# A change to a kernel

A Trainium2 kernel in raw Bass. Each change is traced through the code before it is run; then its result is given, and at the end why.

## The inputs

From the reference program:

~~~python
kernel_name = 'mk_prb_d1_jaxref_r4_421ae0'
_drawn_inputs = setup_inputs
def setup_inputs(seed: int=0):
    np.random.seed(seed)
    _w = jnp.asarray
    def _L0_attn_setup():
        import jax, jax.numpy as jnp
        import numpy as np
        D_MODEL = 256
        N_HEADS = 16
        HEAD_DIM = D_MODEL // N_HEADS
        BUCKET = 64
        key = jax.random.key(seed)
        k1, k2, k3 = jax.random.split(key, 3)
        B, T = (4, 1024)
        x = jax.random.normal(k1, (B, T, D_MODEL), dtype=jnp.float32)
        W_qkv = jax.random.normal(k2, (3 * D_MODEL, D_MODEL), dtype=jnp.float32) * D_MODEL ** (-0.5)
        W_out = jax.random.normal(k3, (D_MODEL, D_MODEL), dtype=jnp.float32) * D_MODEL ** (-0.5)
        return {'x': x, 'W_qkv': W_qkv, 'W_out': W_out}
    _L0_attn_in = _L0_attn_setup()
    def _L0_ffn_setup():
        import jax, jax.numpy as jnp
        import numpy as np
        BLOCK = 16
        _GRID = jnp.array([0.0, 0.5, 1.0, 1.5, 2.0, 3.0, 4.0, 6.0], dtype=jnp.float32)
        _MID = jnp.array([0.25, 0.75, 1.25, 1.75, 2.5, 3.5, 5.0], dtype=jnp.float32)
        def fp4_quant_dequant(x):
            shape = x.shape
            xb = x.reshape(shape[:-1] + (shape[-1] // BLOCK, BLOCK))
            scale = jnp.max(jnp.abs(xb), axis=-1, keepdims=True) / 6.0
            scale = jnp.maximum(scale, jnp.float32(1e-12))
            xn = xb / scale
            idx = jnp.searchsorted(_MID, jnp.abs(xn))
            q = _GRID[idx] * jnp.sign(xn) * scale
            return q.reshape(shape)
        def fp4_linear(x, w):
            xq = fp4_quant_dequant(x)
            wq = fp4_quant_dequant(w)
            return jnp.einsum('bsk,nk->bsn', xq, wq)
        key = jax.random.key(seed)
        k1, k2, k3, k4 = jax.random.split(key, 4)
        H, I = (256, 704)
        x = jax.random.normal(k1, (4, 1024, H), dtype=jnp.float32)
        w_gate = jax.random.normal(k2, (I, H), dtype=jnp.float32) * 0.02
        w_up = jax.random.normal(k3, (I, H), dtype=jnp.float32) * 0.02
        w_down = jax.random.normal(k4, (H, I), dtype=jnp.float32) * 0.02
        return {'x': x, 'w_gate': w_gate, 'w_up': w_up, 'w_down': w_down}
    _L0_ffn_in = _L0_ffn_setup()
    _d = {'L0_attn_x': _L0_attn_in['x'], 'L0_attn_W_qkv': _L0_attn_in['W_qkv'], 'L0_attn_W_out': _L0_attn_in['W_out'], 'L0_ffn_w_gate': _L0_ffn_in['w_gate'], 'L0_ffn_w_up': _L0_ffn_in['w_up'], 'L0_ffn_w_down': _L0_ffn_in['w_down']}
    _x0 = _d['L0_attn_x']
    _d['L0_attn_x'] = jax.random.normal(jax.random.fold_in(jax.random.key(seed), 1), (8, 2048, 256), dtype=_x0.dtype)
    del _x0
    return _d
def setup_inputs(seed=0):
    import zlib
    import numpy as np
    out = dict(_drawn_inputs(seed))
    spreads = {}
    factors = {}
    for name, (base, spread) in spreads.items():
        noise = np.random.default_rng([zlib.crc32(name.encode()), seed]).standard_normal(out[name].shape)
        drawn = base * np.exp(spread * noise) if base else spread * noise
        out[name] = jnp.asarray(drawn.astype(out[name].dtype))
    for name, factor in factors.items():
        out[name] = (out[name] * factor).astype(out[name].dtype)
    return out
~~~

## The kernel

This version passes the check below. Parts that the changes do not touch are left out, as marked.

~~~python
import concourse.bass as bass
from concourse import mybir
from contextlib import ExitStack
def linear_attention_fp4_ffn_block(nc, x, wqkv_t, wout_t, wgate, wup, wdown, out):
    fp32, fp16, bf16, i32, u16 = mybir.dt.float32, mybir.dt.float16, mybir.dt.bfloat16, mybir.dt.int32, mybir.dt.uint16
    ALU = mybir.AluOpType
    ACT = mybir.ActivationFunctionType
    AX = mybir.AxisListType
    ABSMAX = bass.bass_isa.ReduceOp.absmax
    P = 128
    NTOK, D = x.shape
    NT = NTOK // P
    NP = NT // 2
    HEADS, HD = 16, 16
    BUCKET = 64
    SEQ = 2048
    SEQ_TILES = SEQ // BUCKET
    KC = D // P
    HG = 2
    HH = HEADS // (2 * HG)
    VW = HH * HD
    HE = HD + 1
    CW = HH * HE
    SW = CW + HH
    F = wgate.shape[0]
    FH = F // 2
    BL = 16
    XB, FB = D // BL, F // BL
# ... lines 29 to 32 left out
    WP = F // WR
# ... lines 34 to 42 left out
    XCH = 8
    STORE_LAG = 3
    LOAD_LEAD = 4
    MATRICES = (("gate", WP, WR * D), ("up", WP, WR * D), ("down", P, KC * F))
    ctx = ExitStack()
    with ctx:
        def sb(name, shape, dt=fp32):
            return ctx.enter_context(nc.sbuf_tensor(name, shape, dt))
        def pb(name):
            return ctx.enter_context(nc.psum_tensor(name, [P, 512], fp32))
        def sem(name):
            return ctx.enter_context(nc.semaphore(name))
# ... lines 55 to 72 left out
        q_cols = sb("q_cols", [P, KC, 3 * F], fp16)
        wblk = sb("wblk", [P, 3, 4, WR * XB])
# ... lines 75 to 80 left out
        c_o = sb("c_o", [P, 1])
        c_d = sb("c_d", [P, 1])
        c_gu = sb("c_gu", [P, 1])
# ... lines 84 to 90 stand in the diff
        var_mul = sb("var_mul", [P, 1])
        var_add = sb("var_add", [P, 1])
        xring = sb("xring", [P, XCH, 2, D])
# ... lines 94 to 96 left out
        var_scaled = sb("var_scaled", [P, 2, 1])
        var_eps = sb("var_eps", [P, 2, 1])
# ... lines 99 to 104 stand in the diff
        qexp = sb("qexp", [P, 2, D])
        qt = sb("qt", [P, 2, D])
# ... lines 107 to 113 left out
        att_s = sb("att_s", [P, 2, 2, D], fp16)
# ... lines 115 to 117 left out
        xs_hi = sb("xs_hi", [P, 2 * XB], bf16)
        xs_lo = sb("xs_lo", [P, 2 * XB], fp16)
        xq_s = sb("xq_s", [P, 2, 2, D], fp16)
# ... lines 121 to 123 left out
        h = sb("h", [P, 2, F])
        hrow = sb("hrow", [P, 3, 1])
        hs_hi = sb("hs_hi", [P, 2 * FB], bf16)
        hs_lo = sb("hs_lo", [P, 2 * FB], fp16)
        c_row = sb("c_row", [P, 2, 1])
        hx_v = sb("hx_v", [P, F + D])
        hx_u = sb("hx_u", [P, F + D], fp16)
        hx_q = sb("hx_q", [P, F + D], u16)
# ... lines 132 to 137 stand in the diff
        outp = pb("outp")
        trp = pb("trp")
        prep_banks = [nump, outp, *unit[1]]
        tr32 = trp[:, 0:2 * P]
        tr16 = trp[:, 0:2 * P].bitcast(fp16)
        attp, downp = outp[:, 0:D], outp[:, D:2 * D]
        w_in = [sem(f"{name}_in") for name in ("gate", "up", "down", "qkv", "out")]
        x_in = sem("x_in")
# ... lines 146 to 152 stand in the diff
        mat_hi = [sem(f"{name}_hi") for name, _, _ in MATRICES]
        mat_lo = [sem(f"{name}_lo") for name, _, _ in MATRICES]
# ... lines 155 to 158 left out
        mean_done = sem("mean_done")
# ... lines 160 to 168 stand in the diff
        q_exp = sem("q_exp")
        kv_done = sem("kv_done")
        qt_tr = sem("qt_tr")
        qt_done = sem("qt_done")
# ... lines 173 to 176 left out
        att_hi = sem("att_hi")
# ... lines 178 to 183 stand in the diff
        tanh_done = sem("tanh_done")
# ... lines 185 to 187 left out
        sp_turn = sem("sp_turn")
        hqt_done = [sem(f"hqt_done{par}") for par in range(2)]
        c_row_done = sem("c_row_done")
        h_scaled = sem("h_scaled")
# ... lines 192 to 197 stand in the diff
            nth = per if nth is None else nth
            if isinstance(t, int):
                return 0 if t < 0 else NT * per if t >= NT else t * per + nth
            return t * per + nth
        def turned(t, par):
            return t * 8 + (16 - 8 * par)
        def begun(t):
            return not isinstance(t, int) or t >= 0
        def is_tile(t):
            return not isinstance(t, int) or 0 <= t < NT
# ... lines 208 to 211 left out
        def over_pairs(ap):
            return ap.rearrange("p (o c) -> p o c", o=1).broadcast_to([P, BL // 2, ap.shape[1]])
        block = ctx.enter_context(nc.Block())
        @block.sync
        def _(sp):
            for done, dst, src in ((w_in[3], raw_qkv, wqkv_t.rearrange("(c p) n -> p c n", p=P)),
                                   (w_in[4], raw_out, wout_t.rearrange("(c p) n -> p c n", p=P))):
                sp.dma_start(dst[:, :, :], src).then_inc(done, 16)
            for i in range(2):
                sp.dma_start(raw_gate[i:WP:2, :, :], wgate.rearrange("(o i b) k -> i b o k", o=WR, i=2)[i]).then_inc(w_in[0], 16)
            sp.dma_start(raw_down[:, :, :], wdown.rearrange("(c p) k -> p c k", p=P)).then_inc(w_in[2], 16)
            SP_N = SEQ_TILES // 2
            halves = [slice(s * BUCKET, (s + 1) * BUCKET) for s in range(2)]
            def load(q, n):
                i = q * SP_N + n
                if not isinstance(i, int) or i >= 1:
                    sp.wait_ge(x_in, i * 32)
                sp.sem_inc(sp_turn, 1)
                if not isinstance(i, int) or i >= XCH:
                    sp.wait_ge(x_out, (i - XCH + 1) * 32)
                sp.sem_inc(sp_turn, 1)
                for s in range(2):
                    sp.dma_start(xring[halves[s], n % XCH, :, :], x_dram[q, n, s]).then_inc(x_in, 16)
            def store(q, n):
                i = q * SP_N + n
# ... lines 237 to 250 stand in the diff
                sp.sem_inc(sp_turn, 1)
                sp.dma_start_transpose(xqt[:, par, :, :].rearrange("p s (c k) -> p (s c) k", k=P),
                                       xq_s[:, par, :, :].rearrange("p s k -> p (s k)")).then_inc(xqt_done[par], 16)
            def turn_h(t, par):
                if not is_tile(t):
                    return
                sp.wait_ge(hq_step, after(t, 9))
                sp.sem_inc(sp_turn, 1)
                if begun(t - 2):
                    sp.wait_ge(proj_done, after(t - 2))
                sp.sem_inc(sp_turn, 1)
                sp.dma_start_transpose(hqt[:, par, :, :], hq_s[:, par, :]).then_inc(hqt_done[par], 16)
            def turn_att(t, par):
                if not is_tile(t):
                    return
                sp.wait_ge(att_lo, after(t))
                sp.sem_inc(sp_turn, 1)
                if begun(t - 2):
                    sp.wait_ge(proj_done, after(t - 2))
# ... lines 270 to 280 stand in the diff
                    load(*((q, n + LOAD_LEAD) if not isinstance(n, int) or n + LOAD_LEAD < SP_N else (q + 1, n + LOAD_LEAD - SP_N)))
                if stores:
                    store(*((q, n - STORE_LAG) if not isinstance(n, int) or n >= STORE_LAG else (q - 1, n - STORE_LAG + SP_N)))
# ... lines 284 to 289 stand in the diff
            for n in range(STORE_LAG, 2 * LOAD_LEAD):
                pair(0, n)
            with sp.Fori(2 * LOAD_LEAD, SP_N - LOAD_LEAD) as n:
                pair(0, n)
            with sp.Fori(1, last) as q:
# ... lines 295 to 298 left out
                with sp.Fori(STORE_LAG, SP_N - LOAD_LEAD) as n:
# ... lines 300 to 307 left out
            sp.wait_ge(x_out, NP * 32)
        @block.gpsimd
        def _(pool):
            nc.gpsimd.memset(ident32[:, :], 0.0).then_inc(pool_zero, 1)
            nc.gpsimd.memset(mask[:, :, :], 1.0).then_inc(pool_zero, 1)
            nc.gpsimd.memset(neg_half[:, :], -0.5).then_inc(pool_zero, 1)
            nc.gpsimd.memset(zeros16[:, :], 0.0).then_inc(pool_zero, 1)
# ... lines 315 to 319 left out
            nc.gpsimd.affine_select(out=ident32[:, :], in_=ident32[:, :], compare_op=ALU.not_equal, fill=1.0,
# ... lines 321 to 327 left out
            nc.gpsimd.tensor_copy(ident16[:, :], ident32[:, :]).then_inc(consts, 1)
            for s in range(2):
# ... lines 330 to 336 stand in the diff
            def low_att(t, par):
                if not is_tile(t):
                    return
# ... lines 340 to 345 stand in the diff
                pool.wait_ge(squares_done, after(t))
                if begun(t - 2):
                    pool.wait_ge(xn_done, after(t - 2))
                nc.gpsimd.tensor_tensor(var_scaled[:, par, :], squares[:, par, :], var_mul[:, :], ALU.mult)\
                    .then_inc(rstd_step, 1)
                pool.wait_ge(rstd_step, after(t, 4, 1))
                nc.gpsimd.tensor_tensor(var_eps[:, par, :], var_scaled[:, par, :], var_add[:, :], ALU.add)\
# ... lines 353 to 358 left out
                nc.gpsimd.tensor_tensor(shift[:, par, :], neg_mean[:, par, :], rstd[:, par, :], ALU.mult)\
# ... lines 360 to 366 stand in the diff
            pool.wait_ge(w_max, 6)
# ... lines 368 to 380 left out
        def _(act):
            def high_rows(m):
                act.wait_ge(mat_step[m], 10)
                nc.scalar.activation(q_rows[0:WP, m, 0, :], mat_mid[m][:, :], ACT.Copy).then_inc(mat_hi[m], 1)
            def high_cols():
                act.wait_ge(mat_step[2], 10)
                for i in range(2):
                    nc.scalar.activation(q_cols[:, :, i * F:(i + 1) * F], mat_mid[2][:, :].rearrange("p (c k) -> p c k", k=F),
                                         ACT.Copy).then_inc(mat_hi[2], 1)
            def copy_rows(m):
                for part in range(2):
                    for c in range(KC):
                        i = m * 4 + part * 2 + c
                        act.wait_ge(prep_tr, i + 1)
                        nc.scalar.activation((w_gate, w_up)[m][:, part, c, :], prep_banks[i % 4][:, :].bitcast(fp16)[:, 0:F],
                                             ACT.Copy).then_inc(prep_ev, 1)
# ... lines 397 to 415 left out
            def squares_of(n, d):
# ... lines 417 to 419 left out
                nc.scalar.activation(scratch[:, :], xring[:, (n + d // 2) % XCH, d % 2, :], ACT.Square,
                                     bias=neg_mean[:, d % 2, :], accum_out=squares[:, d % 2, :])\
                    .then_inc(squares_done, 1)
            def normalise_waits(t):
                if not is_tile(t):
# ... lines 425 to 445 stand in the diff
                kv = unit[par][0]
                act.wait_ge(qkv_done, after(t))
                act.wait_ge(ctx_done, 1 + after(t - 2))
                nc.scalar.activation(kexp[:, par, :], kv[:, 0:D], ACT.Exp, scale=c_q[:, :]).then_inc(kv_done, 1)
                for s in range(2):
                    rows = slice(s * BUCKET, (s + 1) * BUCKET)
                    nc.scalar.activation(vaug[rows, par, :, :, s, :].rearrange("p g f (h e) -> p (g f) h e", e=HE)[:, :, :, 0:HD],
                                         kv[rows, D:2 * D].rearrange("p (o h e) -> p o h e", h=HH, e=HD), ACT.Copy,
                                         scale=2.0 ** -19).then_inc(kv_done, 1)
            def exp_q(t, par):
# ... lines 456 to 460 left out
                nc.scalar.activation(qexp[:, par, :], qsh[:, par, :], ACT.Exp, scale=c_q[:, :]).then_inc(q_exp, 1)
            def copy_qt(t, par):
# ... lines 463 to 465 left out
                if begun(t - 2):
                    act.wait_ge(num_done, after(t - 2))
                nc.scalar.activation(qt[:, par, :], tr32, ACT.Copy).then_inc(qt_done, 1)
            def high_att(t, par):
                if not is_tile(t):
                    return
                act.wait_ge(att_step, after(t, 4))
# ... lines 473 to 478 stand in the diff
                act.wait_ge(gu_done, after(t, 2, half + 1))
                if begun(t - 1):
                    act.wait_ge(ga_done, after(t - 1, 2, half + 1))
                nc.scalar.activation(th[:, half, :], unit[(par + half) % 2][0][:, 0:FH], ACT.Tanh, scale=c_g[:, :])\
                    .then_inc(tanh_done, 1)
# ... lines 484 to 490 stand in the diff
                if not is_tile(t):
# ... lines 492 to 498 stand in the diff
                    return
                act.wait_ge(hq_step, after(t, 9, 5))
                nc.scalar.activation(hs_hi[:, :].rearrange("p (b i) -> p b i", i=2), twice(hblk[:, 1, :]), ACT.Copy,
                                     scale=hrow[:, 2, :]).then_inc(h_scaled, 1)
            def snapshot(t):
# ... lines 504 to 506 left out
                if begun(t - 1):
                    act.wait_ge(num_done, after(t - 1))
                for f in range(2):
                    rows = slice(f * VW, (f + 1) * VW)
                    sums = ctxp[rows, 0:2 * HG * CW].rearrange("p (i c) -> p i c", c=CW)
                    kept = snap[rows, :, :, f, :].rearrange("p g s c -> p (g s) c")
                    for h in range(HH):
                        cols = slice(h * HE, (h + 1) * HE)
                        nc.scalar.activation(kept[:, :, cols], sums[:, :, cols], ACT.Copy, scale=mask[rows, f, h:h + 1])\
                            .then_inc(snap_done, 1)
            def step(n, d):
# ... lines 518 to 535 stand in the diff
                snapshot(k + 1)
# ... lines 537 to 540 left out
            for n, (w, dst) in enumerate(((raw_qkv, w_qkv), (raw_out, w_out))):
                act.wait_ge(factors, 8)
                nc.scalar.activation(dst[:, 0, :, :], w[:, :, :], ACT.Copy, scale=wscale[:, n:n + 1]).then_inc(proj_hi, 1)
# ... lines 544 to 551 left out
            for i, (dst, parts) in enumerate(((w_down_cat[:, 0:4, :], P), (w_down_cat[:, 4:8, :], P),
# ... lines 553 to 556 left out
                nc.scalar.activation(dst, src.rearrange("k (m n) -> k m n", n=D), ACT.Copy).then_inc(prep_ev, 1)
# ... lines 558 to 567 left out
        def _(dve):
# ... lines 569 to 574 left out
            def per_block(m, i):
                _, rows, width = MATRICES[m]
                return wblk[0:rows, m, i, 0:width // BL]
            def spread(m, i):
                _, rows, width = MATRICES[m]
# ... lines 580 to 605 left out
            def round_w(m):
                _, rows, width = MATRICES[m]
# ... lines 608 to 615 left out
            def times_scales_w(m):
                _, rows, width = MATRICES[m]
# ... lines 618 to 654 left out
            def attention(t, par, part):
# ... lines 656 to 670 left out
                if part == 3:
# ... lines 672 to 674 left out
                    nc.vector.tensor_tensor(att[:, par, :].rearrange("p (i h e) -> p i h e", h=HH, e=HD),
                                            num[:, :, 0:CW].rearrange("p i (h e) -> p i h e", e=HE)[:, :, :, 0:HD],
                                            drec[:, :, :].rearrange("p i (h o) -> p i h o", o=1)
                                            .broadcast_to([P, 2 * HG, HH, HD]), ALU.mult).then_inc(att_step, 1)
# ... lines 679 to 687 left out
            def times_up(t, half, par):
# ... lines 689 to 693 left out
                nc.vector.tensor_tensor(h[:, par, half * FH:(half + 1) * FH], ga[:, half, :],
                                        unit[(par + half) % 2][1][:, 0:FH], ALU.mult).then_inc(h_done, 1)
# ... lines 696 to 701 left out
            def block_max_x(t, par):
                if not is_tile(t):
                    return
                dve.wait_ge(xn_done, after(t))
                nc.vector.tensor_reduce(xblk[:, 0, :], xn[:, par, :].rearrange("p (b j) -> p b j", j=BL), AX.X, ALU.max,
                                        apply_absolute_value=True).then_inc(xq_step, 1)
            def hx_after(u, nth):
# ... lines 709 to 715 stand in the diff
                    dve.wait_ge(hq_step, after(t, 9, 1))
                    nc.vector.tensor_scalar(hblk[:, 1, :], hblk[:, 0, :], SIX_TIE * 2.0 ** 11, h_floor[:, :], ALU.mult, ALU.max)\
                        .then_inc(hq_step, 1)
            def over_one(t, u):
                do_h, do_x = is_tile(t), is_tile(u)
                if do_h:
                    dve.wait_ge(hq_step, after(t, 9, 2))
# ... lines 723 to 729 stand in the diff
                if is_tile(t):
                    dve.wait_ge(hq_step, after(t, 9, 3))
                    if begun(t - 1):
                        dve.wait_ge(c_row_done, after(t - 1))
                    nc.vector.tensor_scalar(hrow[:, 1, :], hrow[:, 0, :], 2.0 ** -23, None, ALU.mult)\
# ... lines 735 to 740 left out
            def over_scales_h(t, par):
                if not is_tile(t):
                    return
                dve.wait_ge(hx_step, hx_after(t + 3, 1))
                rows = lambda ap: ap.rearrange("p (o b i) -> p o b i", b=FB, i=2)
                nc.vector.tensor_tensor(rows(hx_v[:, 0:F]), rows(h[:, par, :]), pairs_of(hblk[:, 2, :]), ALU.mult)\
                    .then_inc(hq_step, 1)
            def over_scales_x(t, par):
                if not is_tile(t):
                    return
                dve.wait_ge(hx_step, hx_after(t, 1))
                nc.vector.tensor_tensor(hx_v[:, F:F + D].rearrange("p (o b i) -> p o b i", b=XB, i=2),
                                        xn[:, par, :].rearrange("p (b o i) -> p o b i", b=XB, i=2),
                                        pairs_of(xblk[:, 2, :]), ALU.mult).then_inc(xq_step, 1)
            def round_hx(t, u, part):
# ... lines 756 to 758 left out
                both = slice(0 if do_h else F, F + D if do_x else F)
                if part == 0:
# ... lines 761 to 767 stand in the diff
                    dve.wait_ge(hx_step, hx_after(u, 2))
# ... lines 769 to 775 stand in the diff
                if not is_tile(t):
                    return
                rows = lambda ap: ap.rearrange("p (o c) -> p o c", c=2 * FB)
                if part == 0:
                    dve.wait_ge(hx_step, hx_after(t + 3, 3))
                    if begun(t - 2):
                        dve.wait_ge(hqt_done[par], turned(t - 2, par))
                else:
# ... lines 784 to 801 stand in the diff
                    nc.vector.tensor_tensor(xs_lo[:, :].rearrange("p (b i) -> p b i", i=2), twice(xblk[:, 1, :]),
                                            xs_hi[:, :].rearrange("p (b i) -> p b i", i=2), ALU.subtract).then_inc(xq_step, 1)
                if is_tile(t):
                    dve.wait_ge(h_scaled, after(t))
# ... lines 806 to 830 stand in the diff
                max_q(k + 1, odd)
                over_one(k - 1, k + 2)
                row_scale(k - 1)
                shift_q(k + 1, odd)
                over_row(k - 1)
# ... lines 836 to 844 stand in the diff
                attention(k, par, 0)
                scale_h(k - 1, odd, 0)
                attention(k, par, 1)
                scale_h(k - 1, odd, 1)
# ... lines 849 to 887 left out
            nc.vector.tensor_scalar(c_gu[:, :], pow2[:, 2:3], pow2[:, 3:4], 2.0 ** -44 * UNTIE ** 2, ALU.mult, ALU.mult).then_inc(factors, 1)
            dve.wait_ge(factors, 7)
            nc.vector.tensor_scalar(wscale[:, :], wscale[:, :], 2.0 ** 14, None, ALU.mult).then_inc(factors, 1)
            nc.vector.tensor_scalar(c_d[:, :], c_gu[:, :], pow2[:, 4:5], 2.0 ** -12 * UNTIE, ALU.mult, ALU.mult).then_inc(factors, 1)
            nc.vector.reciprocal(h_floor[:, :], c_gu[:, :]).then_inc(factors, 1)
            dve.wait_ge(factors, 10)
            nc.vector.tensor_scalar(h_floor[:, :], h_floor[:, :], 2.0 * TINY * 2.0 ** 11, None, ALU.mult).then_inc(factors, 1)
# ... lines 895 to 916 left out
                    step(n, d)
# ... lines 918 to 924 stand in the diff
            def three_passes(outs, stat_hi, stat_lo, hi, lo, first, last):
# ... lines 926 to 928 left out
                    nc.tensor.matmul(o, stat_hi, m, start=False, stop=False)
# ... lines 930 to 957 stand in the diff
                for c in range(KC):
                    hi, lo = ((w_qkv[:, s, c, D:3 * D], w_qkv[:, s, c, 0:D]) for s in range(2))
                    last = three_passes(outs, xnt[:, par, 0, c * P:(c + 1) * P], xnt[:, par, 1, c * P:(c + 1) * P],
                                        hi, lo, c == 0, c == KC - 1)
                last.then_inc(qkv_done, 1)
            def transpose_q(t, par):
# ... lines 964 to 970 stand in the diff
                last.then_inc(qt_tr, 1)
            def bucket(t, par, clears):
# ... lines 973 to 975 left out
                pe.wait_ge(qt_done, after(t))
                if begun(t - 1):
                    pe.wait_ge(att_step, after(t - 1, 4))
                for g in range(HG):
                    for s in range(2):
                        rows = slice(s * BUCKET, (s + 1) * BUCKET)
                        last = nc.tensor.matmul(nump[rows, g * 2 * SW:(g + 1) * 2 * SW],
                                                qt[:, par, g * P + s * BUCKET:g * P + (s + 1) * BUCKET],
                                                snap[:, g, s, :, :].rearrange("p f c -> p (f c)"), start=True, stop=True)
                last.then_inc(num_done, 1)
# ... lines 986 to 989 left out
                for g in range(HG):
                    for f in range(2):
                        last = nc.tensor.matmul(ctxp[f * VW:(f + 1) * VW, g * 2 * CW:(g + 1) * 2 * CW],
# ... lines 993 to 995 left out
                last.then_inc(ctx_done, 1)
            def gate_up(t, half, par, chunks=range(KC)):
                if not is_tile(t):
                    return
                gate, up = unit[(par + half) % 2]
                pe.wait_ge(xqt_done[par], turned(t, par))
                if half == 0:
                    if begun(t - 1) and 0 in chunks:
                        pe.wait_ge(h_done, after(t - 1, 2))
                elif 0 in chunks:
                    pe.wait_ge(q_shift, after(t + 1))
                    pe.wait_ge(kv_done, after(t + 1, 3))
                cols = slice(half * FH, (half + 1) * FH)
                for c in chunks:
                    hi, lo = ((w_gate[:, s, c, cols], w_up[:, s, c, cols]) for s in range(2))
                    last = three_passes((gate[:, 0:FH], up[:, 0:FH]), xqt[:, par, 0, c * P:(c + 1) * P],
                                        xqt[:, par, 1, c * P:(c + 1) * P], hi, lo, c == 0, c == KC - 1)
                if KC - 1 in chunks:
                    last.then_inc(gu_done, 1)
            def project_att(t, par):
                if not is_tile(t):
# ... lines 1017 to 1023 stand in the diff
            def project_h(t, par):
                if not is_tile(t):
                    return
                pe.wait_ge(hqt_done[par], turned(t, par))
                for m in range(HT):
                    nc.tensor.matmul(downp, hqt[:, par, m, :], w_down_cat[:, m, :], start=(m == 0), stop=False)
                    if m < FC:
                        nc.tensor.matmul(downp, hqt[:, par, m, :], w_down_lo[:, m, :], start=False, stop=False)
                nc.tensor.matmul(downp, hqt[0:FR, par, FC, :], w_down_lo[0:FR, FC, :], start=False, stop=True)\
                    .then_inc(proj_done, 1)
            def step(n, d, ends=False):
                k, par, odd = 2 * n + d, d, 1 - d
# ... lines 1036 to 1045 stand in the diff
            clear_context()
            step(-2, 0)
            step(-2, 1)
            step(-1, 0)
            for n in range(2):
# ... lines 1051 to 1053 left out
                for part in range(2):
                    pe.wait_ge((mat_hi, mat_lo)[part][n], 1)
                    for c in range(KC):
# ... lines 1057 to 1060 left out
                        for r in range(WR):
                            last = nc.tensor.transpose(bank[:, r * WP:(r + 1) * WP],
                                                       q_rows[0:WP, n, part, r * D + c * P:r * D + (c + 1) * P],
                                                       ident16[0:WP, 0:WP])
                        last.then_inc(prep_tr, 1)
            pe.wait_ge(mat_hi[2], 2)
            lo0 = 2 * F
            for i, starts in enumerate(([m * P for m in range(0, 4)], [m * P for m in range(4, 8)],
# ... lines 1069 to 1075 left out
                for m, at in enumerate(starts):
                    for c in range(KC):
                        last = nc.tensor.transpose(bank[0:width, m * D + c * P:m * D + (c + 1) * P],
# ... lines 1079 to 1098 left out
def kernel(L0_attn_x, L0_attn_W_qkv, L0_attn_W_out, L0_ffn_w_gate, L0_ffn_w_up, L0_ffn_w_down):
# ... lines 1100 to 1102 left out
    B, T, D = L0_attn_x.shape
    BL = 16
# ... lines 1105 to 1124 left out
~~~

## The check

Each version is built for the chip and then run in the instruction-level simulator with its race detector on. The run must end, and the outputs must be finite and agree with the reference within bounds. A version can fail by a data race, a semaphore race, a deadlock, NaN or inf, wrong values, a read of memory that it has not written, or a refusal by the build. The simulator fills memory that was never written with NaN and refuses most reads of bytes that still belong to an earlier tile.

## Change 1, to the kernel above

~~~diff
--- before.py
+++ after.py
@@ -84,7 +84,6 @@
         h_floor = sb("h_floor", [P, 1])
         ident32 = sb("ident32", [P, P])
         ident16 = sb("ident16", [P, P], fp16)
-        minus16 = sb("minus16", [P, P], fp16)
         mask = sb("mask", [P, 2, HH])
         zeros16 = sb("zeros16", [P, 2 * HG * CW], fp16)
         neg_half = sb("neg_half", [P, 1])
@@ -99,6 +98,7 @@
         rstd = sb("rstd", [P, 2, 1])
         shift = sb("shift", [P, 2, 1])
         xn = sb("xn", [P, 2, D])
+        xn_s = sb("xn_s", [P, 2, 2, D], fp16)
         xnt = sb("xnt", [P, 2, 2, D], fp16)
         qmax = sb("qmax", [P, 2, HEADS])
         qsh = sb("qsh", [P, 2, D])
@@ -132,6 +132,7 @@
         hq_s = q_flat[:, 0:4 * F].rearrange("p (t k) -> p t k", t=2)
         hqt = q_flat[:, 4 * F:4 * F + 2 * HT * P].rearrange("p (t m k) -> p t m k", t=2, k=P)
         osum = sb("osum", [P, 2, D])
+        att_o = sb("att_o", [P, D])
         unit = [[pb("unit0a"), pb("unit0b")], [pb("unit1a"), pb("unit1b")]]
         ctxp = pb("ctxp")
         nump = pb("nump")
@@ -146,7 +147,6 @@
         x_out = sem("x_out")
         pool_zero = sem("pool_zero")
         consts = sem("consts")
-        minus_ready = sem("minus_ready")
         w_max = sem("w_max")
         factors = sem("factors")
         mat_step = [sem(f"{name}_step") for name, _, _ in MATRICES]
@@ -160,9 +160,9 @@
         squares_done = sem("squares_done")
         rstd_step = sem("rstd_step")
         xn_done = sem("xn_done")
-        xnt_tr = sem("xnt_tr")
-        xnt_split = sem("xnt_split")
-        xnt_less = sem("xnt_less")
+        xn_hi = sem("xn_hi")
+        xn_lo = sem("xn_lo")
+        xn_turned = [sem(f"xn_turned{par}") for par in range(2)]
         qkv_done = sem("qkv_done")
         q_max = sem("q_max")
         q_shift = sem("q_shift")
@@ -178,6 +178,7 @@
         att_lo = sem("att_lo")
         att_turned = [sem(f"att_turned{par}") for par in range(2)]
         xq_step = sem("xq_step")
+        xq_made = sem("xq_made")
         hx_step = sem("hx_step")
         xqt_done = [sem(f"xqt_done{par}") for par in range(2)]
         gu_done = sem("gu_done")
@@ -192,6 +193,8 @@
         x_scaled = sem("x_scaled")
         proj_done = sem("proj_done")
         o_step = sem("o_step")
+        att_scaled = sem("att_scaled")
+        x_added = sem("x_added")
         x_dram = x.rearrange("(q s n t p) d -> q n s p t d", s=2, t=2, p=BUCKET, n=SEQ_TILES // 2)
         out_dram = out.rearrange("(q s n t p) d -> q n s p t d", s=2, t=2, p=BUCKET, n=SEQ_TILES // 2)
         def after(t, per=1, nth=None):
@@ -237,14 +240,14 @@
                 if not isinstance(i, int) or i >= 1:
                     sp.wait_ge(x_out, i * 32)
                 sp.sem_inc(sp_turn, 1)
-                sp.wait_ge(o_step, (i + 1) * 4)
+                sp.wait_ge(o_step, (i + 1) * 2)
                 sp.sem_inc(sp_turn, 1)
                 for s in range(2):
                     sp.dma_start(out_dram[q, n, s], xring[halves[s], n % XCH, :, :]).then_inc(x_out, 16)
             def turn_xq(t, par):
                 if not is_tile(t):
                     return
-                sp.wait_ge(xq_step, after(t, 6))
+                sp.wait_ge(xq_made, after(t, 2))
                 sp.sem_inc(sp_turn, 1)
                 if begun(t - 2):
                     sp.wait_ge(gu_done, after(t - 2, 2))
@@ -270,11 +273,22 @@
                 sp.sem_inc(sp_turn, 1)
                 sp.dma_start_transpose(att_t[:, par, :, :].rearrange("p s (c k) -> p (s c) k", k=P),
                                        att_s[:, par, :, :].rearrange("p s k -> p (s k)")).then_inc(att_turned[par], 16)
+            def turn_xn(t, par):
+                if not is_tile(t):
+                    return
+                sp.wait_ge(xn_lo, after(t))
+                sp.sem_inc(sp_turn, 1)
+                if begun(t - 2):
+                    sp.wait_ge(qkv_done, after(t - 2))
+                sp.sem_inc(sp_turn, 1)
+                sp.dma_start_transpose(xnt[:, par, :, :].rearrange("p s (c k) -> p (s c) k", k=P),
+                                       xn_s[:, par, :, :].rearrange("p s k -> p (s k)")).then_inc(xn_turned[par], 16)
             def turn(i):
                 for d in range(2):
                     turn_xq(2 * i + d + 1, 1 - d)
                     turn_att(2 * i + d - 1, 1 - d)
                     turn_h(2 * i + d - 1, 1 - d)
+                    turn_xn(2 * i + d + 3, 1 - d)
             def pair(q, n, loads=True, stores=True):
                 turn(q * SP_N + n)
                 if loads:
@@ -284,6 +298,9 @@
             last = NT // SEQ_TILES - 1
             for n in range(LOAD_LEAD):
                 load(0, n)
+            turn_xn(0, 0)
+            turn_xn(1, 1)
+            turn_xn(2, 0)
             turn(-1)
             for n in range(STORE_LAG):
                 pair(0, n, stores=False)
@@ -330,7 +347,6 @@
                 pool.wait_ge(consts, 1 + s)
                 nc.gpsimd.memset(vaug[s * BUCKET:(s + 1) * BUCKET, :, :, :, s, HD:CW:HE], 1.0).then_inc(consts, 1)
             pool.wait_ge(consts, 3)
-            nc.gpsimd.tensor_tensor(minus16[:, :], zeros16[:, 0:P], ident16[:, :], ALU.subtract).then_inc(minus_ready, 1)
             for g in range(HG):
                 for s in range(2):
                     nc.gpsimd.tensor_copy(snap[:, g, s, :, CW:SW], mask[:, :, :]).then_inc(consts, 1)
@@ -340,6 +356,32 @@
                 pool.wait_ge(att_hi, after(t))
                 nc.gpsimd.tensor_tensor(att_s[:, par, 1, :], att[:, par, :], att_s[:, par, 0, :], ALU.subtract)\
                     .then_inc(att_lo, 1)
+            def low_xn(t, par):
+                if not is_tile(t):
+                    return
+                pool.wait_ge(xn_hi, after(t))
+                nc.gpsimd.tensor_tensor(xn_s[:, par, 1, :], xn[:, par, :], xn_s[:, par, 0, :], ALU.subtract).then_inc(xn_lo, 1)
+            def scale_x(t, par):
+                if not is_tile(t):
+                    return
+                rows = lambda ap: ap.rearrange("p (o c) -> p o c", c=2 * XB)
+                pool.wait_ge(hx_step, t * 3 + 3)
+                pool.wait_ge(xq_step, after(t, 4))
+                if begun(t - 2):
+                    pool.wait_ge(xqt_done[par], turned(t - 2, par))
+                nc.gpsimd.tensor_tensor(rows(xq_s[:, par, 0, :]), rows(hx_q[:, F:F + D].bitcast(fp16)), over_pairs(xs_hi[:, :]), ALU.mult)\
+                    .then_inc(xq_made, 1)
+                nc.gpsimd.tensor_tensor(rows(xq_s[:, par, 1, :]), rows(hx_q[:, F:F + D].bitcast(fp16)), over_pairs(xs_lo[:, :]), ALU.mult)\
+                    .then_inc(xq_made, 1)
+            def add_x(n, d):
+                t = 2 * n + d
+                if not is_tile(t):
+                    return
+                pool.wait_ge(att_scaled, after(t))
+                if begun(t - 2):
+                    pool.wait_ge(o_step, after(t - 2))
+                nc.gpsimd.tensor_tensor(osum[:, d % 2, :], att_o[:, :], xring[:, (n + d // 2) % XCH, d % 2, :], ALU.add)\
+                    .then_inc(x_added, 1)
             def rstd_of(t, par):
                 if not is_tile(t):
                     return
@@ -360,7 +402,10 @@
                     .then_inc(rstd_step, 1)
             def step(n, d):
                 k, par, odd = 2 * n + d, d, 1 - d
+                scale_x(k + 1, odd)
+                add_x(n, d - 3)
                 low_att(k - 1, odd)
+                low_xn(k + 3, odd)
                 rstd_of(k + 4, par)
             step(-2, 0)
             step(-2, 1)
@@ -425,21 +470,21 @@
                     return
                 act.wait_ge(rstd_step, after(t, 4))
                 if begun(t - 2):
-                    act.wait_ge(xnt_tr, after(t - 2))
-                if begun(t - 2):
-                    act.wait_ge(xq_step, after(t - 2, 6, 3))
+                    act.wait_ge(xn_lo, after(t - 2))
+                if begun(t - 2):
+                    act.wait_ge(xq_step, after(t - 2, 4, 3))
             def normalise(n, d):
                 if not is_tile(2 * n + d):
                     return
                 nc.scalar.activation(xn[:, d % 2, :], xring[:, (n + d // 2) % XCH, d % 2, :], ACT.Identity,
                                      bias=shift[:, d % 2, :], scale=rstd[:, d % 2, :]).then_inc(xn_done, 1)
-            def split_xnt(t, par, part):
-                if not is_tile(t):
-                    return
-                act.wait_ge((xnt_tr, xnt_less)[part], after(t))
-                if part == 0 and begun(t - 2):
-                    act.wait_ge(qkv_done, after(t - 2))
-                nc.scalar.activation(xnt[:, par, part, :], tr32, ACT.Copy).then_inc(xnt_split, 1)
+            def high_xn(t, par):
+                if not is_tile(t):
+                    return
+                act.wait_ge(xn_done, after(t))
+                if begun(t - 2):
+                    act.wait_ge(xn_turned[par], turned(t - 2, par))
+                nc.scalar.activation(xn_s[:, par, 0, :], xn[:, par, :], ACT.Copy).then_inc(xn_hi, 1)
             def exp_k(t, par):
                 if not is_tile(t):
                     return
@@ -473,6 +518,13 @@
                 if begun(t - 2):
                     act.wait_ge(att_turned[par], turned(t - 2, par))
                 nc.scalar.activation(att_s[:, par, 0, :], att[:, par, :], ACT.Copy).then_inc(att_hi, 1)
+            def scale_att(t):
+                if not is_tile(t):
+                    return
+                act.wait_ge(proj_done, after(t))
+                if begun(t - 1):
+                    act.wait_ge(x_added, after(t - 1))
+                nc.scalar.activation(att_o[:, :], attp, ACT.Copy, scale=c_o[:, :]).then_inc(att_scaled, 1)
             def tanh_gate(t, half, par):
                 if not is_tile(t):
                     return
@@ -484,7 +536,9 @@
             def scales_x(t):
                 if not is_tile(t):
                     return
-                act.wait_ge(xq_step, after(t, 6, 2))
+                act.wait_ge(xq_step, after(t, 4, 2))
+                if begun(t - 1):
+                    act.wait_ge(xq_made, after(t - 1, 2))
                 nc.scalar.activation(xs_hi[:, :].rearrange("p (b i) -> p b i", i=2), twice(xblk[:, 1, :]), ACT.Copy)\
                     .then_inc(x_scaled, 1)
             def factor_of_row(t, par):
@@ -492,7 +546,7 @@
                     return
                 act.wait_ge(hq_step, after(t, 9, 4))
                 if begun(t - 2):
-                    act.wait_ge(o_step, after(t - 2, 2))
+                    act.wait_ge(o_step, after(t - 2))
                 nc.scalar.activation(c_row[:, par, :], hrow[:, 1, :], ACT.Copy, scale=c_d[:, :]).then_inc(c_row_done, 1)
             def scales_h(t):
                 if not is_tile(t):
@@ -518,18 +572,18 @@
                 k, par, odd = 2 * n + d, d, 1 - d
                 high_att(k - 1, odd)
                 exp_k(k + 1, odd)
+                scale_att(k - 3)
                 exp_q(k + 1, odd)
                 scales_x(k + 2)
                 scales_h(k - 1)
                 tanh_gate(k, 0, par)
-                split_xnt(k + 2, par, 0)
                 normalise_waits(k + 3)
                 mean_waits(n, d + 4)
-                split_xnt(k + 2, par, 1)
                 tanh_gate(k, 1, par)
                 factor_of_row(k - 1, odd)
                 normalise(n, d + 3)
                 mean_of(n, d + 4)
+                high_xn(k + 3, odd)
                 squares_wait(k + 4)
                 copy_qt(k + 1, odd)
                 squares_of(n, d + 4)
@@ -709,7 +763,7 @@
                 return u * 3 + nth
             def block_scales(t, u):
                 if is_tile(u):
-                    dve.wait_ge(xq_step, after(u, 6, 1))
+                    dve.wait_ge(xq_step, after(u, 4, 1))
                     nc.vector.tensor_scalar(xblk[:, 1, :], xblk[:, 0, :], SIX_TIE * 2.0 ** 11, XS * TINY * 2.0 ** 11, ALU.mult, ALU.max)\
                         .then_inc(xq_step, 1)
                 if is_tile(t):
@@ -723,7 +777,7 @@
                     nc.vector.tensor_reduce(hrow[:, 0, :], hblk[:, 1, :], AX.X, ALU.max).then_inc(hq_step, 1)
                 if do_h or do_x:
                     if do_x:
-                        dve.wait_ge(xq_step, after(u, 6, 2))
+                        dve.wait_ge(xq_step, after(u, 4, 2))
                     both = slice(0 if do_h else FB, FB + XB if do_x else FB)
                     nc.vector.reciprocal(blk[:, 2, both], blk[:, 1, both]).then_inc(hx_step, 1)
             def row_scale(t):
@@ -761,7 +815,7 @@
                     if do_h:
                         dve.wait_ge(hq_step, after(t, 9, 6))
                     if do_x:
-                        dve.wait_ge(xq_step, after(u, 6, 3))
+                        dve.wait_ge(xq_step, after(u, 4, 3))
                     nc.vector.tensor_scalar(hx_u[:, both], hx_v[:, both].bitcast(bf16)[:, 1:2 * (both.stop - both.start):2],
                                             SHRINK, None, ALU.mult).then_inc(hx_step, 1)
                 if part == 1:
@@ -769,7 +823,7 @@
                     if begun(t - 1):
                         dve.wait_ge(hq_step, after(t - 1, 9))
                     if begun(u - 1):
-                        dve.wait_ge(xq_step, after(u - 1, 6))
+                        dve.wait_ge(xq_made, after(u - 1, 2))
                     nc.vector.tensor_scalar(hx_q[:, both], hx_u[:, both].bitcast(u16), GRID16, -GRID16, ALU.add, ALU.add)\
                         .then_inc(hx_step, 1)
             def scale_h(t, par, part):
@@ -784,18 +838,6 @@
                     dve.wait_ge(hq_step, after(t, 9, 7))
                 nc.vector.tensor_tensor(rows(hq_s[:, par, part * F:(part + 1) * F]), rows(hx_q[:, 0:F].bitcast(fp16)),
                                         over_pairs((hs_hi, hs_lo)[part][:, :]), ALU.mult).then_inc(hq_step, 1)
-            def scale_x(t, par):
-                if not is_tile(t):
-                    return
-                rows = lambda ap: ap.rearrange("p (o c) -> p o c", c=2 * XB)
-                dve.wait_ge(hx_step, hx_after(t, 3))
-                dve.wait_ge(xq_step, after(t, 6, 4))
-                if begun(t - 2):
-                    dve.wait_ge(xqt_done[par], turned(t - 2, par))
-                nc.vector.tensor_tensor(rows(xq_s[:, par, 0, :]), rows(hx_q[:, F:F + D].bitcast(fp16)), over_pairs(xs_hi[:, :]), ALU.mult)\
-                    .then_inc(xq_step, 1)
-                nc.vector.tensor_tensor(rows(xq_s[:, par, 1, :]), rows(hx_q[:, F:F + D].bitcast(fp16)), over_pairs(xs_lo[:, :]), ALU.mult)\
-                    .then_inc(xq_step, 1)
             def low_scales(t, u):
                 if is_tile(u):
                     dve.wait_ge(x_scaled, after(u))
@@ -806,25 +848,17 @@
                     nc.vector.scalar_tensor_tensor(hs_lo[:, :].rearrange("p (b i) -> p b i", i=2), twice(hblk[:, 1, :]), hrow[:, 2, :],
                                                    hs_hi[:, :].rearrange("p (b i) -> p b i", i=2), ALU.mult,
                                                    ALU.subtract).then_inc(hq_step, 1)
-            def add_up(n, d, part):
+            def add_up(n, d):
                 t = 2 * n + d
                 if not is_tile(t):
                     return
                 here = xring[:, (n + d // 2) % XCH, d % 2, :]
-                if part == 0:
-                    dve.wait_ge(proj_done, after(t))
-                    if begun(t - 2):
-                        dve.wait_ge(o_step, after(t - 2, 2))
-                    nc.vector.scalar_tensor_tensor(osum[:, d % 2, :], attp, c_o[:, :], here, ALU.mult, ALU.add)\
-                        .then_inc(o_step, 1)
-                else:
-                    dve.wait_ge(o_step, after(t, 2, 1))
-                    dve.wait_ge(c_row_done, after(t))
-                    nc.vector.scalar_tensor_tensor(here, downp, c_row[:, d % 2, :], osum[:, d % 2, :], ALU.mult,
-                                                   ALU.add).then_inc(o_step, 1)
+                dve.wait_ge(x_added, after(t))
+                dve.wait_ge(c_row_done, after(t))
+                nc.vector.scalar_tensor_tensor(here, downp, c_row[:, d % 2, :], osum[:, d % 2, :], ALU.mult, ALU.add)\
+                    .then_inc(o_step, 1)
             def step(n, d):
                 k, par, odd = 2 * n + d, d, 1 - d
-                scale_x(k + 1, odd)
                 block_max_x(k + 2, par)
                 block_max_h(k - 1, odd)
                 block_scales(k - 1, k + 2)
@@ -836,9 +870,8 @@
                 over_scales_h(k - 1, odd)
                 over_scales_x(k + 2, par)
                 round_hx(k - 1, k + 2, 0)
-                add_up(n, d - 3, 0)
                 round_hx(k - 1, k + 2, 1)
-                add_up(n, d - 3, 1)
+                add_up(n, d - 3)
                 gate_h(k, 0, par)
                 low_scales(k - 1, k + 2)
                 times_up(k, 0, par)
@@ -918,7 +951,6 @@
         @block.tensor
         def _(pe):
             pe.wait_ge(consts, 7)
-            pe.wait_ge(minus_ready, 1)
             def clear_context():
                 nc.tensor.matmul(ctxp[:, 0:2 * HG * CW], zeros16[:, 0:P], zeros16[:, :], start=True, stop=True,
                                  skip_group_check=True).then_inc(ctx_done, 1)
@@ -930,28 +962,10 @@
                 for o, m in zip(outs, hi):
                     end = nc.tensor.matmul(o, stat_lo, m, start=False, stop=last)
                 return end
-            def transpose_xn(t, par):
-                if not is_tile(t):
-                    return
-                pe.wait_ge(xn_done, after(t))
-                if begun(t - 2):
-                    pe.wait_ge(qt_done, after(t - 2))
-                elif t > 0:
-                    pe.wait_ge(xnt_split, after(t - 1, 2))
-                for c in range(KC):
-                    last = nc.tensor.matmul(tr32[:, c * P:(c + 1) * P], xn[:, par, c * P:(c + 1) * P], ident32[:, :],
-                                            start=(c == 0), stop=False, is_transpose=True, skip_group_check=True)
-                last.then_inc(xnt_tr, 1)
-            def less_xn(t, par):
-                if not is_tile(t):
-                    return
-                pe.wait_ge(xnt_split, after(t, 2, 1))
-                nc.tensor.matmul(tr32, minus16[:, :], xnt[:, par, 0, :], start=False, stop=True, skip_group_check=True)\
-                    .then_inc(xnt_less, 1)
             def project_qkv(t, par):
                 if not is_tile(t):
                     return
-                pe.wait_ge(xnt_split, after(t, 2))
+                pe.wait_ge(xn_turned[par], turned(t, par))
                 if begun(t - 2):
                     pe.wait_ge(h_done, after(t - 2, 2, 1))
                 outs = (unit[par][0][:, :], unit[par][1][:, 0:D])
@@ -964,7 +978,8 @@
                 if not is_tile(t):
                     return
                 pe.wait_ge(q_exp, after(t))
-                pe.wait_ge(xnt_split, after(t + 1, 2))
+                if begun(t - 1):
+                    pe.wait_ge(qt_done, after(t - 1))
                 for c in range(KC):
                     last = nc.tensor.transpose(tr32[:, c * P:(c + 1) * P], qexp[:, par, c * P:(c + 1) * P],
                                                ident32[:, :])
@@ -1017,7 +1032,7 @@
                     return
                 pe.wait_ge(att_turned[par], turned(t, par))
                 if begun(t - 1):
-                    pe.wait_ge(o_step, after(t - 1, 2))
+                    pe.wait_ge(o_step, after(t - 1))
                 for c in range(KC):
                     three_passes((attp,), att_t[:, par, 0, c * P:(c + 1) * P], att_t[:, par, 1, c * P:(c + 1) * P],
                                  (w_out[:, 0, c, :],), (w_out[:, 1, c, :],), c == 0, c == KC - 1)
@@ -1036,10 +1051,7 @@
                 project_qkv(k + 1, odd)
                 bucket(k, par, ends)
                 gate_up(k, 0, par)
-                transpose_xn(k + 2, par)
-                gate_up(k, 1, par, (0,))
-                less_xn(k + 2, par)
-                gate_up(k, 1, par, (1,))
+                gate_up(k, 1, par)
                 transpose_q(k + 1, odd)
                 project_att(k - 2, par)
                 project_h(k - 2, par)
~~~

### Trace

1. Hunks in the diff's order.
- Buffers: `minus16` goes. `xn_s` [P,2,2,D] fp16 and `att_o` [P,D] fp32 come.
- Semaphores: `minus_ready`, `xnt_tr`, `xnt_split`, `xnt_less` go. `xn_hi`, `xn_lo`, `xn_turned[2]`, `xq_made`, `att_scaled`, `x_added` come.
- SP: `store` counts `o_step` once per tile, and `turn_xq` waits on `xq_made`. New `turn_xn` is called in `turn` and three times before `turn(-1)`.
- Pool: the `minus16` write goes. `low_xn`, `scale_x`, `add_x` are added.
- ACT: `split_xnt` becomes `high_xn`, `scale_att` is added, and the `xq_step`/`o_step` waits are recounted.
- DVE: `scale_x` and the first half of `add_up` go, and the waits are recounted.
- PE: `transpose_xn` and `less_xn` go. `project_qkv` waits on `xn_turned`, and `transpose_q` waits on `qt_done`.

2. `xq_step` now has four increments per tile: `block_max_x`, `block_scales`, `over_scales_x`, `low_scales`. `scale_x` waits `after(t, 4)` and `hx_step` at `t * 3 + 3`, which equals `hx_after(t, 3)`. Could the inputs be overwritten under Pool? `hx_q` is rewritten by `round_hx` part 1, which waits `xq_made, after(u - 1, 2)`. `xs_lo` is rewritten later on DVE, past that same wait. `xs_hi` is rewritten by `scales_x`, which waits `xq_made, after(t - 1, 2)`. All three close.

3. DVE lost the waits inside `scale_x`. Is `hx_u` or `xblk` left open? `over_scales_x` waits `hx_after(t, 1)`, which lies above the previous tile's third count, so the earlier read of `hx_u` is finished. `block_scales` waits `after(u, 4, 1)`, which lies above the previous tile's fourth count, so `low_scales` has finished with `xblk[:, 1]`. Both close.

4. Output path: `scale_att` reads `attp` after `proj_done` and increments `att_scaled`. `add_x` waits for that and writes `osum`. `add_up` waits `x_added`, reads `downp`, overwrites the ring slot and increments `o_step`. The next `project_att` waits `o_step, after(t - 1)`. So ACT, DVE and PE take the `outp` bank in turn. Pool touches only SBUF (`att_o`, `xring`, `osum`), as the Trainium skill requires of GpSimd. `att_o` is protected by `x_added, after(t - 1)`. `store` waits `(i + 1) * 2`, two tiles of one increment each. These close.

5. `scale_att(k - 3)` and `add_x(n, d - 3)` need steps up to k = NT + 2 on ACT and Pool. The loop ends of those queues are left out, so nothing is concluded from them.

6. Steady state of the new transpose: `turn(i)` calls `turn_xn(2 * i + d + 3, 1 - d)`. For i = 0 these are tiles 3 and 4, for i = 1 tiles 5 and 6. Tile 3 has parity 1, and `1 - d` with d = 0 is 1. A middle trip i = 10 gives 23 and 24. Past the last tile `is_tile` returns. Each tile should therefore be turned once, given a start that covers exactly tiles 0 to 2.

7. What does the start cover? The lines are `turn_xn(0, 0)`, `turn_xn(1, 1)`, `turn_xn(2, 0)`, and then `turn(-1)`. Inside `turn(-1)`, d = 0 gives tile 2·(−1)+0+3 = 1 with parity 1, and d = 1 gives tile 2·(−1)+1+3 = 2 with parity 0. Both satisfy `is_tile`. So tiles 1 and 2 are transposed twice. Does any guard stop the second call? `turn_xn` has only `if not is_tile(t): return` and waits on `xn_lo` and `qkv_done`, all of them lower bounds already met. Nothing stops it.

8. Counts: `turned(1, 1)` = 8 + 8 = 16 and `turned(3, 1)` = 24 + 8 = 32. The two DMAs for tile 1 take `xn_turned[1]` to 32 before tile 3 is transposed. Likewise `turned(2, 0)` = 32 and `turned(4, 0)` = 48, while tiles 0, 2, 2 already make 48. From then on every `xn_turned` wait is met one turn early.

9. Is the second tile-1 transpose ordered after the first? SP in between waits `xn_lo` ≥ 3 and `qkv_done` ≥ 1 for tile 2. `qkv_done` 1 comes from `project_qkv(0)`, which waited on `xn_turned[0]`. `xn_lo` 3 comes through `high_xn(2)`, which also waited on `xn_turned[0]`. Neither chain contains `xn_turned[1]`. The Trainium skill states that DMAs sharing an engine or queue are not ordered and that only the full completion semaphore is. So two writes of `xnt[:, 1]` stand without an order.

10. Readers: `project_qkv(1)` waits `xn_turned[1]` ≥ 16, which the first DMA can meet, and reads `xnt[:, 1]`. The second DMA is issued once `project_qkv(0)` is done and rewrites the same bytes, since for t = 1 `begun(-1)` is false and no `qkv_done` is awaited for tile 1. `high_xn(3)` likewise waits only for 16 before writing `xn_s[:, 1, 0, :]`, which the second DMA may still be reading. Later, `project_qkv(3)` passes at 32 with no order to tile 3's own transpose.

11. Could SP block before reaching the repeat? `turn_xn(2)` needs `qkv_done` of tile 0, which needs tile 0's transpose, already issued, and the weights. `xn_lo` 3 comes from Pool step k = −1, and the only turn that `high_xn(2)` waits for is tile 0's. No cycle appears in the printed lines, so the duplicate DMA is issued.

12. The other moved read: `transpose_q` waits `qt_done, after(t - 1)` before rewriting `tr32`. `copy_qt` is now the only other user of that bank shown, so this closes.

13. Weighing: the repeated transposes of tiles 1 and 2 are certain on every schedule. They produce unordered accesses to `xnt` and `xn_s`, and also a semaphore whose value 16 two unordered DMAs can raise. The unordered write to `xnt[:, 1]` occurs as the second DMA moves its data, before its increment lands, so a data race is the likelier first report and a semaphore race the close alternative. Wrong values would come only later. The forecast is a failure by data race.

Verdict before the run: it fails with a data race (chance of passing: 4 in 100).

### Result

The version failed with a data race.

~~~text
RaceCondition: Single-core race (core 0)
WRITE(xnt) without proper synchronization with prior op WRITE(xnt) that updates xn_turned1 to 16, but this WRITE only waited on xn_turned1 >= 0. Both are SDMA packets (numbered per (queue, engine) ring, over the whole run, in the order their producers registered them): prior is packets on HWDGE queue of SP (qSPDynamicHW) engines 0,1,2,3,4,5,6,7,8,9,10,11,12,13,14,15 (#14 on engine 0); current is packets on HWDGE queue of SP (qSPDynamicHW) engines 0,1,2,3,4,5,6,7,8,9,10,11,12,13,14,15 (#16 on engine 0): the two DMAs spray these bytes over their engines differently (or the simulator does not kno [cut]
Prior Instruction I-83 :  SP DmaTransposeAnt out=[dt.float16@xnt_set+512:[[1024, 128], [128, 4], [1, 128]]] in=[dt.float16@xn_s_set+512:[[1024, 128], [1, 512]]] tile_src_rows=16 tile_src_cols=128  update:S[xn_turned1]+=16
Current Instruction I-92 :  SP DmaTransposeAnt out=[dt.float16@xnt_set+512:[[1024, 128], [128, 4], [1, 128]]] in=[dt.float16@xn_s_set+512:[[1024, 128], [1, 512]]] tile_src_rows=16 tile_src_cols=128  update:S[xn_turned1]+=16
~~~

## Trying a fix

Step 7 found it: I-83 is `turn_xn(1, 1)`, I-92 its repeat from `turn(-1)`, both writing `xnt[:, 1]`, the second having waited for `xn_turned1` >= 0. The message is cut. The repair must turn tiles 1 and 2 once; dropping the two start calls leaves `turn` regular.

~~~diff
--- before.py
+++ after.py
@@ -300,6 +300,4 @@
                 load(0, n)
             turn_xn(0, 0)
-            turn_xn(1, 1)
-            turn_xn(2, 0)
             turn(-1)
             for n in range(STORE_LAG):
~~~

Tile 0 is turned at the start, tiles 1 and 2 by `turn(-1)`, and tile 3 onward by `turn(0)`. Thus `xn_turned` gets 16 per tile, and tile 3's DMA follows `qkv_done` of tile 1. Tile 2 now waits behind `turn_xq(0, 0)`, which needs Pool's `scale_x(0, 0)`; that needs nothing of tile 2. The hidden ACT and Pool loop ends remain the main risk: `scale_att` and `add_x` need two steps beyond `low_att`. Chance of passing: 80 in 100.

The patched version passed the check.

The run confirms that turning tiles 1 and 2 once each clears the race and that no deadlock follows; it was not run on a chip. The patch cures the fault and keeps the change. It gives up the earlier issue of tile 2's turn, now behind `turn_xq(0, 0)`. The forecast's "needs nothing of tile 2" is too wide: `rstd_of(k + 4, par)` at k = -2 puts tile 2 ahead in Pool's queue; what it does not need is tile 2's transpose.

## Why change 1 failed

The Trainium skill's DMA page gives the rule: a DMA's write is ordered after an earlier DMA's write by a wait for the earlier one's full completion count, not by sharing an engine or queue. Before the change no DMA wrote `xnt`: `split_xnt` wrote it on ACT, and waited for `qkv_done` of tile t - 2 before reusing a half.

A chip is open to harm too: after the duplicate, `project_qkv(3)` can pass at 32 before tile 3's transpose has landed, and read old `xnt` data (not run).

The trace in hindsight. The forecast of a data race was right. Step 7 decided it by running `turn(-1)` by hand; step 9 reached the pair of writes that the message prints. Step 8's counts hold: 32 on `xn_turned[1]` after two tile-1 transposes, 48 on `xn_turned[0]` after tiles 0, 2, 2. Step 5 rested on left-out loop ends and said so; the passing run of the patched version settles that doubt for the simulator. Step 11 expected the duplicate to be issued, and the run bore that out for tile 1. The read hazards of step 10 are not named in the message; the deletion removes them as well.

To carry over. When a prologue of explicit calls is put before a helper that makes the same calls, list the tiles which the helper already covers: a repeated DMA that nothing orders after the first one's completion rewrites its buffer unordered, and any repeat puts every later count on its semaphore ahead.
